# A change to a kernel

A Trainium2 kernel in raw Bass. Each change is traced through the code before it is run; then its result is given, and at the end why.

## The inputs

From the reference program:

~~~python
kernel_name = 'mk_prb_d1_jaxref_r4_2d5e0e'
~~~

The reference program's inputs, by name, type and shape:

~~~text
L0_attn_x: float32 [2, 2048, 512]
L0_attn_Wq: float32 [16, 32, 32]
L0_attn_Wdkv: float32 [16, 128, 32]
L0_attn_Wuk: float32 [16, 128, 32]
L0_attn_Wuv: float32 [16, 128, 32]
L0_attn_ln_g: float32 [16, 128]
L0_attn_ln_b: float32 [16, 128]
L0_attn_Wo_h: float32 [16, 32, 32]
L0_attn_Wo: float32 [512, 512]
L0_attn_bo: float32 [512]
L0_ffn_gate_w: float32 [512, 8]
L0_ffn_gate_b: float32 [8]
L0_ffn_expert_w: float32 [8, 512, 512]
L0_ffn_expert_b: float32 [8, 512]
~~~

## The kernel

This version passes the check below. Parts that the changes do not touch are left out, as marked.

~~~python
import numpy as np
import concourse.bass as bass
from concourse import mybir
from contextlib import ExitStack
def layer_kernel(nc, x, Wq, Wdkv, Wuk, Wuv, ln_g, ln_b, Wo_h, Wo, bo,
                 gate_w, gate_b, expert_w, expert_b, out):
    f32, f16, u32, i32 = mybir.dt.float32, mybir.dt.float16, mybir.dt.uint32, mybir.dt.int32
    ALU, ACT, AX = mybir.AluOpType, mybir.ActivationFunctionType, mybir.AxisListType.X
    ds = bass.ds
    B, S, E = x.shape
    H, L, HD = Wdkv.shape
    NE = gate_w.shape[1]
    P = 128
    KB = E // P
    HK = P // HD
    CH = 512
    CT = CH // P
    NC = S // CH
    ST = S // P
    BH = B * H
    V1 = HD + 1
    SCALE = 1.0 / float(L) ** 0.5
    WS = 256.0
    TOP = 2
    NT = B * ST
    PT = -(-(NT * TOP + NE - 1) // 2) * 2
    MS = 64.0
    AHEAD_G = 4
    LOWEST = -3.0e38
    FAR = 32768.0
    EPS = 1e-5
    q_dram = nc.dram_tensor("q_pieces", (2, BH * HD, S), f16, kind="Internal").ap()
    k_dram = nc.dram_tensor("k_pieces", (2, BH * HD, S), f16, kind="Internal").ap()
    v_dram = nc.dram_tensor("v_rows", (BH, P, ST, V1), f32, kind="Internal").ap()
    xn_dram = nc.dram_tensor("xn_rows", (NT * P, 2 * E), f16, kind="Internal").ap()
    id_dram = nc.dram_tensor("token_of_place", (P * PT, 1), u32, kind="Internal").ap()
    y_dram = nc.dram_tensor("expert_rows", (PT * P, E), f32, kind="Internal").ap()
    ctx = ExitStack()
    with ctx:
        def sb(name, shape, dt):
            return ctx.enter_context(nc.sbuf_tensor(name, shape, dt))
        def sem(name):
            return ctx.enter_context(nc.semaphore(name))
# ... lines 44 to 50 left out
        bv_bc = sb("bv_bc", [P, E], f32)
        ident = sb("ident", [P, P], f32)
        ident16 = sb("ident16", [P, P], f16)
        tri = sb("tri", [P, P], f32)
# ... lines 55 to 58 left out
        eps = sb("eps", [P, 1], f32)
        ws_col = sb("ws_col", [P, 1], f32)
        deny = sb("deny", [P, P], f16)
        later = sb("later", [P, 2, 2 * P], f16)
        iota = sb("iota", [P, PT], f32)
        chosen = sb("chosen", [P, TOP, NT, NE], f16)
        place = sb("place", [P, TOP, NT], u32)
        place_at = sb("place_at", [P, TOP, NT], u32)
# ... lines 67 to 69 left out
        token_id = sb("token_id", [P, NT], u32)
        cur = sb("cur", [P, 2 * TOP], u32)
        cur_id = sb("cur_id", [P, AHEAD_G], u32)
        ids = sb("ids", [P, PT], u32)
        x_g0 = sb("x_g0", [P, 2 * E], f16)
        def carve(arena):
            at = [0]
            def take(n, dt=f32):
                w = n if dt == f32 else n // 2
                a = arena[:, at[0]:at[0] + w]
                at[0] += w
                assert at[0] <= arena.shape[1], at[0]
                return a if dt == f32 else a.bitcast(dt)
            return take
# ... lines 84 to 126 left out
        probs = [tB(2 * CH) for _ in range(4)]
        q_st = [tB(S, f16) for _ in range(2)]
        k_st = [tB(S, f16) for _ in range(2)]
        v_sb = [tB(ST * V1).rearrange("p (j f) -> p j f", j=ST) for _ in range(2)]
        ot = [tB(CH) for _ in range(2)]
        PMS = 6
        pm = sb("pm", [P, NC, CT, PMS], f32)
        mx = sb("mx", [P, NC, CT], f32)
        mx16 = sb("mx16", [P, NC, CT], f16)
        half_b = sb("half_b", [P, CT, V1], f32)
# ... lines 137 to 154 left out
        acc = [tD(E) for _ in range(B)]
        y_g = [[tD(E) for _ in range(TOP)] for _ in range(B)]
        x_g = [x_g0[:, :]] + [y_g[q // 2][q % 2].bitcast(f16) for q in range(1, AHEAD_G)]
        junk = bv_bc[:, :].rearrange("p (r c) -> p r c", r=CT)
        PS = ctx.enter_context(nc.psum_tensor("PS", [P, 8, CH], f32))
        s = {n: sem(n) for n in (
            "eb_done w_in wqo_in g_in wo_in gate_in bias_in boc_done bob_ps bob_done zeroed consts wc_ps wc_done gw_done fold_ps fold_done bk_ps bk_done bv_ps bv_done "
            "wot_ps wot_done comb_ps comb_hi comb_done gates_done dve0 "
            "bd_done x_in0 x_in1 stage_in0 stage_in1 stage_free pool_link mv_done sd4_done xn_done xh_done xl_done tp_ps "
            "xt_done y_ps q_ps g_ps prod_done var_done sd_done rs_done xr_done tr2_ps xrt_done qh_done ql_done "
            "k_ps kh_done kl_done vv_ps v_done lg_done dve_rows dve_gates x_out0 x_out1 q_out0 q_out1 k_out0 k_out1 v_out0 v_out1 "
            "ld0 ld1 b_zero s1_ps s1_done mx_done m_ps m_done s2_ps exp_done pv_done ot_done tr_ps norm_done dveB "
            "counted cnt_ps cnt_done placed dveR id_zero id_done ids_in "
            "cur_done xg_in0 xg_in1 xg_in2 xg_in3 gt_ps gT_done z_ps half_done y_done y_st0 y_st1 "
            "xc_in0 xc_in1 o_hi_done o_lo_done otp_ps oT_done proj_ps yg_in0 yg_in1 gather_at acc_done out_done0 out_done1 dveE dve_z"
        ).split()}
        def linker(engine, semaphore, base=0):
            n = [0]
            def link(ins):
                n[0] += 1
                ins.then_inc(semaphore, 1)
                engine.wait_ge(semaphore, count(base + n[0]))
            return link, n
        START = 4
        FROM_ZERO = ("id_zero", "id_done", "ids_in", "xg_in0", "xg_in1", "xg_in2", "xg_in3",
                     "yg_in0", "yg_in1")
        def count(n):
            return n + START
        def start(engine, part):
            for semaphore in [s[name] for name in s if name not in FROM_ZERO][part::5]:
                engine.sem_inc(semaphore, START)
        def wait_stored(engine):
            for h in range(2):
                engine.wait_ge(s[f"q_out{h}"], count(16 * 2 * B * NC))
                engine.wait_ge(s[f"k_out{h}"], count(16 * 2 * B * NC))
                engine.wait_ge(s[f"x_out{h}"], count(16 * B * NC))
                engine.wait_ge(s[f"v_out{h}"], count(16 * NC))
# ... lines 192 to 200 left out
        PER_IT = B * CT
        def ahead_tile(i, p, o, more):
            q = p + o
            if q < 0 or (q >= PER_IT and not more):
                return None
            ii = i + q // PER_IT
            q %= PER_IT
            return ii * PER_IT + q, q // CT, q % CT, ii
        def run_tiles(engine, step):
            for p in range(-ROWS_AHEAD, 0):
                step(0, p, True)
            with engine.Fori(0, NC - 1) as i:
                for p in range(PER_IT):
                    step(i, p, True)
            for p in range(PER_IT):
                step(NC - 1, p, False)
        QUERIES_AHEAD, TURN_AHEAD, ROWS_AHEAD = 2, 3, 4
# ... lines 218 to 229 left out
        UNITS = head_units()
        NU = len(UNITS)
        LAST = {max(k for k, un in enumerate(UNITS) if un[0] == c): c for c in range(NC)}
        FIRST = {min(k for k, un in enumerate(UNITS) if un[0] == c): c for c in range(NC)}
        PIECES = [(i, p, min(CH, P * (i + 1) - CH * p)) for i in range(ST) for p in range(i // CT + 1)]
        NP_ = len(PIECES)
        PV_LAG = 2
        S1_FROM = 5
        LEAD = range(PV_LAG + 1)
        SPAN = range(PV_LAG + 1, 2 * NU + PV_LAG + 1)
        EARLY = NP_ - 2 * S1_FROM
        def slot_pieces(k):
            if k < S1_FROM:
                return [(0, EARLY + 2 * k), (0, EARLY + 2 * k + 1)]
            return [(1, 2 * (k - S1_FROM)), (1, 2 * (k - S1_FROM) + 1)]
        CHUNK_END = {max(n for n, pc in enumerate(PIECES) if pc[0] // CT == c): c for c in range(NC)}
        def slot_max_rows(k):
            done = slot_pieces(k - 1) if k else []
            return [(ahead, CHUNK_END[n]) for ahead, n in done if n in CHUNK_END]
        assert 2 * (NU - S1_FROM) == EARLY and (NP_ - 1) // 2 * 2 + 1 == NP_ - 1
        def free_bank(kk):
            return 7 - UNITS[(kk - PV_LAG) % NU][0] % 2
        @block.sync
        def _(sp):
            start(sp, 0)
# ... lines 255 to 264 left out
            def step(i, p, more):
                at = ahead_tile(i, p, 1, more)
                if at:
                    n, u, tl, ii = at
                    sp.wait_ge(s["stage_free"], count(n - 1))
                    sp.dma_start(stage[tl % 2], ew_v[:, ds(ii * B + u, 1), tl, :].rearrange("p e o -> p (e o)")
                                 ).then_inc(s[f"stage_in{tl % 2}"], 16)
                at = ahead_tile(i, p, ROWS_AHEAD - 1, more)
                if at and at[2] == CT - 1 and more:
                    n, u, tl, ii = at
                    sp.wait_ge(s["xn_done"], count(n + 1))
                    sp.dma_start(x_in[u], x_v[u][:, ds((ii + 1) * CT, CT), :]).then_inc(s[f"x_in{u}"], 16)
                at = ahead_tile(i, p, 0, more)
                if at and at[2] % 2:
                    n, u, tl, ii = at
                    h = tl // 2
                    sp.wait_ge(s["kl_done"], count(n + 1))
                    for z, a in enumerate((k_hi, k_lo)):
                        sp.dma_start(k_v[z][u][:, :, ds(ii * CH + h * 2 * P, 2 * P)],
                                     a[:, :, h * 2 * P:(h + 1) * 2 * P]).then_inc(s[f"k_out{h}"], 16)
                    if tl == CT - 1:
                        sp.wait_ge(s["v_done"], count(n + 1))
                        sp.dma_start(v_v[u][:, :, ds(ii * (CT * V1), CT * V1)],
                                     v_st[u].rearrange("p h t f -> p h (t f)")).then_inc(s[f"v_out{u}"], 16)
                at = ahead_tile(i, p, ROWS_AHEAD, more)
                if at and at[2] % 2:
                    n, u, tl, ii = at
                    h = tl // 2
                    sp.wait_ge(s["xl_done"], count(n + 1))
                    sp.dma_start(xn_v[u][:, ds(ii * CT + h * 2, 2), :],
                                 x16[:, h * 2:h * 2 + 2].rearrange("p t z c -> p t (z c)")).then_inc(s[f"x_out{h}"], 16)
                at = ahead_tile(i, p, QUERIES_AHEAD, more)
                if at and at[2] % 2:
                    n, u, tl, ii = at
                    h = tl // 2
                    sp.wait_ge(s["ql_done"], count(n + 1))
                    for z, a in enumerate((q_hi, q_lo)):
                        sp.dma_start(q_v[z][u][:, :, ds(ii * CH + h * 2 * P, 2 * P)],
                                     a[:, :, h * 2 * P:(h + 1) * 2 * P]).then_inc(s[f"q_out{h}"], 16)
            run_tiles(sp, step)
            wait_stored(sp)
            def load_head(bh, u):
                for st, dram, order in ((q_st[u], q_dram, (0, 0, 1)), (k_st[u], k_dram, (0, 1, 0))):
                    for g, z in enumerate(order):
                        sp.dma_start(st[HD * g:HD * (g + 1), :], dram[z][ds(bh * HD, HD), :]).then_inc(s[f"ld{u}"], 16)
                sp.dma_start(v_sb[u], v_dram[ds(bh, 1), :, :, :].rearrange("o r j f -> (o r) j f")).then_inc(s[f"ld{u}"], 16)
            sp.wait_ge(s["stage_free"], count(NT))
            load_head(0, 0)
            load_head(1, 1)
            with sp.Fori(0, BH // 2 - 1) as it:
                for u in range(2):
                    sp.wait_ge(s["pv_done"], count(NU * (it * 2 + u + 1)))
                    load_head(it * 2 + u + 2, u)
            with sp.Fori(0, PT // 2) as i:
                for u in range(2):
                    sp.wait_ge(s["y_done"], count(i * 2 + u + 1))
                    sp.dma_start(y_dram[ds((i * 2 + u) * P, P), :], y_sb[u]).then_inc(s[f"y_st{u}"], 16)
            def residual(i, u):
                sp.dma_start(xc[u], xc_v[u][ds(i, 1), :, :].rearrange("t p d -> (t p) d")).then_inc(s[f"xc_in{u}"], 16)
            def result(i, u):
                sp.wait_ge(s["acc_done"], count(i * B + u + 1))
                sp.dma_start(out_v[u][ds(i, 1), :, :].rearrange("t p d -> (t p) d"), acc[u]).then_inc(s[f"out_done{u}"], 16)
            for u in range(B):
                residual(0, u)
# ... lines 329 to 337 left out
        def _(pool):
# ... lines 339 to 365 left out
            g.affine_select(out=deny[:], in_=deny[:], compare_op=ALU.not_equal, fill=FAR, base=0,
                            pattern=[[-1, P]], channel_multiplier=1)
            g.affine_select(out=later[:], in_=later[:], compare_op=ALU.is_ge, fill=-FAR, base=0,
                            pattern=[[-P, 2], [1, 2 * P]], channel_multiplier=-1).then_inc(s["consts"], 1)
            base = _n[0]
            def step(i, p, more):
                at = ahead_tile(i, p, 0, more)
                if at:
                    n, u, tl, ii = at
                    lnk, cnt = linker(pool, s["pool_link"], n + base)
                    w = stage[tl % 2]
                    pool.wait_ge(s[f"stage_in{tl % 2}"], count((ii * (PER_IT // 2) + u * (CT // 2) + tl // 2 + 1) * 16))
                    hi = w_hi[:, ds(ii * B + u, 1), tl * E:(tl + 1) * E].rearrange("p e c -> p (e c)")
                    lo = w_lo[:, ds(ii * B + u, 1), tl * E:(tl + 1) * E].rearrange("p e c -> p (e c)")
                    g.tensor_tensor(hi, w, ws_col[:].to_broadcast([P, E]), ALU.mult)
                    lnk(g.tensor_tensor(w, w, ws_col[:].to_broadcast([P, E]), ALU.mult))
                    g.tensor_tensor(lo, w, hi, ALU.subtract).then_inc(s["stage_free"], 1)
                    assert cnt[0] == 1
                at = ahead_tile(i, p, QUERIES_AHEAD, more)
                if at:
                    n, u, tl, ii = at
                    pool.wait_ge(s["rs_done"], count(n + 1))
                    pool.wait_ge(s["tr2_ps"], count(n - 1))
                    g.tensor_tensor(xr[tl % 2].rearrange("p (h d) -> p h d", h=H), xn[:, tl, :].rearrange("p (h d) -> p h d", h=H),
                                    rs[tl % 2][:].unsqueeze(2).to_broadcast([P, H, HD]), ALU.mult).then_inc(s["xr_done"], 1)
            assert CT == KB
            run_tiles(pool, step)
            pool.dma_start(id_dram.rearrange("(p t) o -> p (t o)", p=P), zero_ids[:]).then_inc(s["id_zero"], 16)
            pool.wait_ge(s["id_zero"], 16)
            pool.wait_ge(s["placed"], count(1))
            with pool.Fori(0, NT) as i:
                g.tensor_copy(cur[:, 0:TOP], place_at[:, :, ds(i, 1)].rearrange("p k o -> p (k o)"))
                g.tensor_copy(cur_id[:, 0:1], token_id[:, ds(i, 1)])
                g.drain()
                for k in range(TOP):
                    g.indirect_dma_start(out=id_dram, out_offset=bass.IndirectOffsetOnAxis(ap=cur[:, k:k + 1], axis=0),
                                         in_=cur_id[:, 0:1], in_offset=None).then_inc(s["id_done"], 16)
                pool.wait_ge(s["id_done"], (i + 1) * (16 * TOP))
            pool.wait_ge(s["id_done"], 16 * TOP * NT)
            pool.dma_start(ids[:], id_dram.rearrange("(p t) o -> p (t o)", p=P)).then_inc(s["ids_in"], 16)
            pool.wait_ge(s["ids_in"], 16)
            def gathers(i, first):
                for q in range(AHEAD_G):
                    n = i * AHEAD_G + q
                    if first and q == 1:
                        pool.wait_ge(s["norm_done"], count(NC * BH))
                    pool.wait_ge(s["gt_ps"], count(n - AHEAD_G + 1))
                    g.tensor_copy(cur_id[:, q:q + 1], ids[:, ds(n, 1)]).then_inc(s["cur_done"], 1)
                    pool.wait_ge(s["cur_done"], count(n + 1))
                    pool.sem_inc(s["gather_at"], 1)
                    g.indirect_dma_start(out=x_g[q], out_offset=None, in_=xn_dram,
                                         in_offset=bass.IndirectOffsetOnAxis(ap=cur_id[:, q:q + 1], axis=0)
                                         ).then_inc(s[f"xg_in{q}"], 16)
# ... lines 419 to 436 left out
        def _(act):
# ... lines 438 to 456 left out
            def spread(chunk):
                act.wait_ge(s["mv_done"], count(chunk + 1))
                a.activation(sd4[:], mv[:, :, 1], ACT.Sqrt, bias=eps[:]).then_inc(s["sd4_done"], 1)
            def step(i, p, more):
# ... lines 461 to 501 left out
                if at:
                    n, u, tl, ii = at
                    act.wait_ge(s["var_done"], count(n + 1))
                    act.wait_ge(s["rs_done"], count(n - 1))
                    a.activation(sd[tl % 2][:], var[tl % 2][:], ACT.Sqrt, bias=eps[:], scale=1.0 / WS).then_inc(s["sd_done"], 1)
                at = ahead_tile(i, p, ROWS_AHEAD + 1, more)
                if at and at[2] == 0:
                    spread(at[3] * B + at[1])
            spread(0)
            run_tiles(act, step)
            def max_row(sh, w, c, bank):
                act.wait_ge(s["m_ps"], count(sh * NC + c + 1))
                a.activation(q_st[w][3 * HD:3 * HD + 1, c * CH:(c + 1) * CH], PS[3 * HD:3 * HD + 1, bank, :],
                             ACT.Copy).then_inc(s["m_done"], 1)
            def heads(it, more, span):
                for kk in span:
                    if kk < 2 * NU or more:
                        c, j, (wa, wb), off, _m = UNITS[kk % NU]
                        act.wait_ge(s["s2_ps"], count(it * (2 * NU) + kk + 1))
                        act.wait_ge(s["pv_done"], count(it * (2 * NU) + kk - 3))
                        z = PS[:, 2 + 2 * (kk % 2):4 + 2 * (kk % 2), :].rearrange("p a s -> p (a s)")
                        a.activation(probs[kk % 4][:, 0:off + wb], z[:, 0:off + wb], ACT.Exp,
                                     scale=SCALE).then_inc(s["exp_done"], 1)
                        u, k = divmod(kk, NU)
                        for ahead, cc in slot_max_rows(k):
                            if u + ahead < 2 or more:
                                max_row(it * 2 + u + ahead, (u + ahead) % 2, cc, free_bank(kk))
                    pk = kk - PV_LAG
                    if 0 <= pk < 2 * NU and pk % NU in LAST:
                        q = (pk // NU) * NC + LAST[pk % NU]
                        act.wait_ge(s["pv_done"], count(it * (2 * NU) + pk + 1))
                        act.wait_ge(s["tr_ps"], count(it * (2 * NC) + q - 1))
                        a.activation(ot[q % 2][0:2 * HD + V1, :], PS[0:2 * HD + V1, 6 + q % 2, :], ACT.Copy).then_inc(s["ot_done"], 1)
            for c in range(NC - 1):
                max_row(0, 0, c, 7)
            heads(0, True, LEAD)
            with act.Fori(0, BH // 2 - 1) as it:
                heads(it, True, SPAN)
            heads(BH // 2 - 1, False, SPAN)
            def turned(n, u):
                act.wait_ge(s["gt_ps"], count(n + 1))
                act.wait_ge(s["z_ps"], count(n - 1))
                a.activation(xg_T[u].rearrange("p z k c -> p (z k c)"),
                             PS[:, 4 + 2 * u:6 + 2 * u, :].rearrange("p z c -> p (z c)"), ACT.Copy).then_inc(s["gT_done"], 1)
            with act.Fori(0, PT // 2) as i:
                for u in range(2):
                    turned(i * 2 + u, u)
            def first_piece(i, u):
                n = i * B + u
                act.wait_ge(s["otp_ps"], count(n - 1))
                a.activation(o16[u][:, 0].rearrange("p (h d) -> p h d", h=H),
                             attn[:, ds(i, 1), u * H:(u + 1) * H, :].rearrange("p t h d -> p (t h) d"),
                             ACT.Copy).then_inc(s["o_hi_done"], 1)
            def turned_heads(n, u):
                act.wait_ge(s["otp_ps"], count(n + 1))
                act.wait_ge(s["proj_ps"], count(n - 1))
                a.activation(oT[u].rearrange("p z k c -> p (z k c)"),
                             PS[:, 4 + 2 * u:6 + 2 * u, :].rearrange("p z c -> p (z c)"), ACT.Copy).then_inc(s["oT_done"], 1)
# ... lines 560 to 568 left out
        def _(dve):
# ... lines 570 to 585 left out
            def per_head(t):
                return t.rearrange("p (h d) -> p h d", h=H)
# ... lines 588 to 629 left out
            def step(i, p, more):
# ... lines 631 to 676 left out
                if at and at[2] == CT - 1:
                    lnk, cnt = linker(dve, s["dve_gates"], (ii * B + u) * 2)
                    dve.wait_ge(s["g_ps"], count(n + 1))
                    G = PS[:, 7, 0:CT * 2 * NE].rearrange("p (t z e) -> p t z e", t=CT, z=2)
# ... lines 681 to 738 left out
            for e in range(NE):
                lnk(v.scalar_tensor_tensor(out=r_exp, in0=iota[:], scalar=r_cum[:, e:e + 1], in1=r_exp,
                                           op0=ALU.is_ge, op1=ALU.add))
            v.tensor_scalar(expert_of[:], r_exp, float(NE - 1), None, ALU.min).then_inc(s["placed"], 1)
            dve.wait_ge(s["stage_free"], count(NT))
            wait_stored(dve)
            for w in range(2):
                v.memset(k_st[w][3 * HD:3 * HD + 1, :].bitcast(f32), float(np.full(2, -MS, np.float16).view(np.float32)[0]))
            v.memset(pm[:], LOWEST)
            v.memset(PS[:, 6:8, :], 0.0).then_inc(s["b_zero"], 1)
            dve.wait_ge(s["b_zero"], count(1))
            def piece(sh, n):
                i, p, w = PIECES[n]
                c, r = divmod(i, CT)
                seq = sh * NP_ + n
                dve.wait_ge(s["s1_ps"], count(seq + 1))
                bank = n % 2
                if p < i // CT:
                    ins = v.reduce_max(pm[:, c, r, p:p + 1], PS[:, bank, 0:w], AX)
                else:
                    v.reduce_max(pm[:, c, r, p:p + 1], PS[:, bank, 0:w - P + 1], AX)
                    ins = v.tensor_tensor_reduce(out=junk[:, r, :], in0=PS[:, bank, w - P:w], in1=tri[:], scale=1.0,
                                                 scalar=LOWEST, op0=ALU.add, op1=ALU.max,
                                                 accum_out=pm[:, c, r, PMS - 1:PMS])
                ins.then_inc(s["s1_done"], 1)
                if n in CHUNK_END:
                    dve.wait_ge(s["s1_done"], count(seq + 1))
                    v.reduce_max(mx[:, c, :], pm[:, c, :, :], AX).then_inc(s["mx_done"], 1)
                    dve.wait_ge(s["mx_done"], count((sh * NC + c) * 2 + 1))
                    v.tensor_scalar(mx16[:, c, :], mx[:, c, :], 1.0 / MS, None, ALU.mult).then_inc(s["mx_done"], 1)
            def norm(it, q):
                lnk, cnt = linker(dve, s["dveB"], (it * (2 * NC) + q) * 3)
                dve.wait_ge(s["tr_ps"], count(it * (2 * NC) + q + 1))
                T = PS[:, 6 + q % 2, 0:CT * (2 * HD + V1)].rearrange("p (t f) -> p t f", t=CT)
                dve.wait_ge(s["norm_done"], count(it * (2 * NC) + q))
                lnk(v.tensor_copy(half_b[:], T[:, :, 2 * HD:2 * HD + V1]))
                lnk(v.tensor_tensor(whole[:], T[:, :, 0:V1], half_b[:], ALU.add))
                lnk(v.reciprocal(rden[:], whole[:, :, HD:V1]))
                u, c = divmod(q, NC)
                v.tensor_tensor(attn[:, CT * c:CT * (c + 1), ds(it * 2 + u, 1), :].rearrange("p t o d -> p t (o d)"),
                                whole[:, :, 0:HD], rden[:].to_broadcast([P, CT, HD]), ALU.mult).then_inc(s["norm_done"], 1)
            def heads(it, more, span):
                for kk in span:
                    u, k = divmod(kk, NU)
                    if kk < 2 * NU or more:
                        for ahead, n in slot_pieces(k):
                            if u + ahead < 2 or more:
                                piece(it * 2 + u + ahead, n)
                    pk = kk - PV_LAG - 1
                    if pk >= 0 and pk % NU in LAST:
                        norm(it, (pk // NU) * NC + LAST[pk % NU])
            for n in range(EARLY):
                piece(0, n)
            heads(0, True, LEAD)
# ... lines 793 to 808 left out
            def second_piece(i, u):
                n = i * B + u
                dve.wait_ge(s["o_hi_done"], count(n + 1))
                v.tensor_tensor(o16[u][:, 1].rearrange("p (h d) -> p h d", h=H),
                                attn[:, ds(i, 1), u * H:(u + 1) * H, :].rearrange("p t h d -> p (t h) d"),
                                o16[u][:, 0].rearrange("p (h d) -> p h d", h=H), ALU.subtract).then_inc(s["o_lo_done"], 1)
# ... lines 815 to 833 left out
        def _(pe):
# ... lines 835 to 929 left out
            t.matmul(PS[:, 7, 0:NT * NE], upper[:], r_m16, start=True, stop=True)
            t.matmul(PS[:, 7, NT * NE:2 * NT * NE], ones16, r_m16, start=True, stop=True).then_inc(s["cnt_ps"], 1)
            pe.wait_ge(s["cnt_done"], count(1))
            pe.wait_ge(s["b_zero"], count(1))
            def piece(sh, w, n, first):
                i, p, wd = PIECES[n]
                if not (first and n < 2):
                    pe.wait_ge(s["s1_done"], count(sh * NP_ + n - 1))
                t.matmul(PS[:, n % 2, 0:wd], q_st[w][0:3 * HD, i * P:(i + 1) * P], k_st[w][0:3 * HD, p * CH:p * CH + wd],
                         start=True, stop=True).then_inc(s["s1_ps"], 1)
            def max_row(sh, w, c, normed, bank, copied):
                pe.wait_ge(s["mx_done"], count((sh * NC + c + 1) * 2))
                pe.wait_ge(s["ot_done"], count(copied))
                pe.wait_ge(s["norm_done"], count(normed))
                pe.wait_ge(s["m_done"], count(sh * NC + c))
                for r in range(CT):
                    last = t.matmul(PS[3 * HD:3 * HD + 1, bank, r * P:(r + 1) * P], mx16[:, c, r:r + 1], ident16[:],
                                    start=True, stop=True)
                last.then_inc(s["m_ps"], 1)
            def heads(it, more, span):
                made = 0
                rows = 0
                for kk in span:
                    u, k = divmod(kk, NU)
                    if kk < 2 * NU or more:
                        c, j, wds, off, diag = UNITS[k]
                        pe.wait_ge(s["exp_done"], count(it * (2 * NU) + kk - 1))
                        if k in FIRST:
                            pe.wait_ge(s["m_done"], count((it * 2 + u) * NC + c + 1))
                        z = PS[:, 2 + 2 * (kk % 2):4 + 2 * (kk % 2), :].rearrange("p a s -> p (a s)")
                        beside = [(ahead, n) for ahead, n in slot_pieces(k) if u + ahead < 2 or more]
                        if k == S1_FROM and beside:
                            pe.wait_ge(s[f"ld{1 - u}"], count((it + 1 + u) * LOADS))
                        for a in range(2):
                            at = a * off
                            last = t.matmul(z[:, at:at + wds[a]], k_st[u % 2][0:3 * HD + 1, (j + a) * P:(j + a + 1) * P],
                                            q_st[u % 2][0:3 * HD + 1, (c + 1) * CH - wds[a]:(c + 1) * CH],
                                            start=True, stop=not diag)
                            if diag:
                                wm = 2 * P if (c, j, a) == (0, 0, 1) else P
                                last = t.matmul(z[:, at:at + wm], deny[:], later[:, int(wm > P), 0:wm], start=False, stop=True)
                            if a == 0 and beside:
                                ahead, n = beside[0]
                                piece(it * 2 + u + ahead, (u + ahead) % 2, n, False)
                        last.then_inc(s["s2_ps"], 1)
                    else:
                        beside = []
                    pk = kk - PV_LAG
                    piece_first = 0 <= pk and (pk < 2 * NU or more) and pk % NU in FIRST
                    if beside and piece_first:
                        ahead, n = beside[1]
                        piece(it * 2 + u + ahead, (u + ahead) % 2, n, False)
                    if 0 <= pk and (pk < 2 * NU or more):
                        pu, p_ = divmod(pk, NU)
                        c, j, wds, off, _m = UNITS[p_]
                        pe.wait_ge(s["exp_done"], count(it * (2 * NU) + pk + 1))
                        if p_ in FIRST:
                            pe.wait_ge(s["norm_done"], count(it * (2 * NC) + pu * NC + c - 1))
                            pe.wait_ge(s["m_done"], count(it * (2 * NC) + NC - 1 + rows))
                        for a in range(2):
                            rows_ = slice(2 * HD * a, 2 * HD * a + V1)
                            last = t.matmul(PS[rows_, 6 + c % 2, CH - wds[a]:CH], v_sb[pu % 2][:, j + a, :],
                                            probs[pk % 4][:, a * off:a * off + wds[a]],
                                            start=p_ in FIRST, stop=p_ in LAST)
                        last.then_inc(s["pv_done"], 1)
                    if beside and not piece_first:
                        ahead, n = beside[1]
                        piece(it * 2 + u + ahead, (u + ahead) % 2, n, False)
                    if kk < 2 * NU or more:
                        for ahead, cc in slot_max_rows(k):
                            if u + ahead < 2 or more:
                                max_row(it * 2 + u + ahead, (u + ahead) % 2, cc, it * (2 * NC) + made, free_bank(kk),
                                        it * (2 * NC) + (pk // NU) * NC + UNITS[pk % NU][0])
                                rows += 1
                    tk = kk - PV_LAG - 1
                    if tk >= 0 and tk % NU in LAST:
                        q = (tk // NU) * NC + LAST[tk % NU]
                        pe.wait_ge(s["ot_done"], count(it * (2 * NC) + q + 1))
                        pe.wait_ge(s["m_done"], count(it * (2 * NC) + NC - 1 + rows))
                        for r in range(CT):
                            W_ = 2 * HD + V1
                            last = t.transpose(PS[:, 6 + q % 2, r * W_:(r + 1) * W_], ot[q % 2][0:W_, r * P:(r + 1) * P], ident[0:W_, 0:W_])
                        last.then_inc(s["tr_ps"], 1)
                        made += 1
            LOADS = 7 * 16
            pe.wait_ge(s["ld0"], count(LOADS))
            for n in range(EARLY):
                piece(0, 0, n, True)
                if n in CHUNK_END:
                    max_row(0, 0, CHUNK_END[n], 0, 7, 0)
            heads(0, True, LEAD)
            with pe.Fori(0, BH // 2 - 1) as it:
                heads(it, True, SPAN)
            heads(BH // 2 - 1, False, SPAN)
            pe.wait_ge(s["norm_done"], count(NC * BH))
            def turn(n, i, q):
                u = q % 2
# ... lines 1027 to 1079 left out
_INS = ["x", "Wq", "Wdkv", "Wuk", "Wuv", "ln_g", "ln_b", "Wo_h", "Wo", "bo", "gate_w", "gate_b", "expert_w", "expert_b"]
def kernel(L0_attn_x, L0_attn_Wq, L0_attn_Wdkv, L0_attn_Wuk, L0_attn_Wuv, L0_attn_ln_g, L0_attn_ln_b, L0_attn_Wo_h,
# ... lines 1082 to 1090 left out
    for name, value in zip(_INS, given):
        a = _np.ascontiguousarray(value)
        arrays[f"in_{name}"] = a
        args.append(nc.dram_tensor(f"in_{name}", a.shape, _mybir.dt.from_np(a.dtype), kind="ExternalInput").ap())
    out = nc.dram_tensor("out_0", tuple(L0_attn_x.shape), _mybir.dt.float32, kind="ExternalOutput").ap()
# ... lines 1096 to 1099 left out
~~~

## The check

Each version is built for the chip and then run in the instruction-level simulator with its race detector on. The run must end, and the outputs must be finite and agree with the reference within bounds. A version can fail by a data race, a semaphore race, a deadlock, NaN or inf, wrong values, a read of memory that it has not written, or a refusal by the build. The simulator fills memory that was never written with NaN and refuses most reads of bytes that still belong to an earlier tile. The race detector takes semaphore waits and drains, with what follows from them, as order. Queue order serves between TensorE's matmuls and transposes, except in the row-tile case below; on another engine it does not order a compute instruction's write after an earlier compute instruction's read, whatever the distance. It also counts as data races, when nothing orders them, two engines on one PSUM bank and 32-partition quadrant, reads included; two matmuls from different row tiles of one tiling mode into one bank and quadrant; and two Pool instructions in which different Q7 cores both read or both write the same 16 partitions, the cores being counted from each operand's start partition. A wait on an engine's compute instruction covers its earlier compute instructions. Most reads of SBUF or PSUM bytes last written under another tensor's name are refused, padding included.

## Change 1, to the kernel above

~~~diff
--- before.py
+++ after.py
@@ -59,7 +59,7 @@
         eps = sb("eps", [P, 1], f32)
         ws_col = sb("ws_col", [P, 1], f32)
         deny = sb("deny", [P, P], f16)
-        later = sb("later", [P, 2, 2 * P], f16)
+        later = sb("later", [P, P], f16)
         iota = sb("iota", [P, PT], f32)
         chosen = sb("chosen", [P, TOP, NT, NE], f16)
         place = sb("place", [P, TOP, NT], u32)
@@ -129,7 +129,7 @@
         k_st = [tB(S, f16) for _ in range(2)]
         v_sb = [tB(ST * V1).rearrange("p (j f) -> p j f", j=ST) for _ in range(2)]
         ot = [tB(CH) for _ in range(2)]
-        PMS = 6
+        PMS = NC
         pm = sb("pm", [P, NC, CT, PMS], f32)
         mx = sb("mx", [P, NC, CT], f32)
         mx16 = sb("mx16", [P, NC, CT], f16)
@@ -155,7 +155,6 @@
         acc = [tD(E) for _ in range(B)]
         y_g = [[tD(E) for _ in range(TOP)] for _ in range(B)]
         x_g = [x_g0[:, :]] + [y_g[q // 2][q % 2].bitcast(f16) for q in range(1, AHEAD_G)]
-        junk = bv_bc[:, :].rearrange("p (r c) -> p r c", r=CT)
         PS = ctx.enter_context(nc.psum_tensor("PS", [P, 8, CH], f32))
         s = {n: sem(n) for n in (
             "eb_done w_in wqo_in g_in wo_in gate_in bias_in boc_done bob_ps bob_done zeroed consts wc_ps wc_done gw_done fold_ps fold_done bk_ps bk_done bv_ps bv_done "
@@ -163,7 +162,8 @@
             "bd_done x_in0 x_in1 stage_in0 stage_in1 stage_free pool_link mv_done sd4_done xn_done xh_done xl_done tp_ps "
             "xt_done y_ps q_ps g_ps prod_done var_done sd_done rs_done xr_done tr2_ps xrt_done qh_done ql_done "
             "k_ps kh_done kl_done vv_ps v_done lg_done dve_rows dve_gates x_out0 x_out1 q_out0 q_out1 k_out0 k_out1 v_out0 v_out1 "
-            "ld0 ld1 b_zero s1_ps s1_done mx_done m_ps m_done s2_ps exp_done pv_done ot_done tr_ps norm_done dveB "
+            "ld0 ld1 b_zero s1_ps s1_done mx_done small_at m16_done row_in0 row_in1 row_in2 row_in3 s2_ps exp_done mask_at mask_done "
+            "pv_done ot_done tr_ps halves_done norm_done dveB "
             "counted cnt_ps cnt_done placed dveR id_zero id_done ids_in "
             "cur_done xg_in0 xg_in1 xg_in2 xg_in3 gt_ps gT_done z_ps half_done y_done y_st0 y_st1 "
             "xc_in0 xc_in1 o_hi_done o_lo_done otp_ps oT_done proj_ps yg_in0 yg_in1 gather_at acc_done out_done0 out_done1 dveE dve_z"
@@ -234,21 +234,20 @@
         PIECES = [(i, p, min(CH, P * (i + 1) - CH * p)) for i in range(ST) for p in range(i // CT + 1)]
         NP_ = len(PIECES)
         PV_LAG = 2
-        S1_FROM = 5
-        LEAD = range(PV_LAG + 1)
-        SPAN = range(PV_LAG + 1, 2 * NU + PV_LAG + 1)
+        S1_FROM = 8
+        LEAD = range(PV_LAG + 2)
+        SPAN = range(PV_LAG + 2, 2 * NU + PV_LAG + 2)
         EARLY = NP_ - 2 * S1_FROM
+        DIAG = {k: d for d, k in enumerate(k for k, un in enumerate(UNITS) if un[4])}
+        ND = len(DIAG)
         def slot_pieces(k):
             if k < S1_FROM:
                 return [(0, EARLY + 2 * k), (0, EARLY + 2 * k + 1)]
             return [(1, 2 * (k - S1_FROM)), (1, 2 * (k - S1_FROM) + 1)]
         CHUNK_END = {max(n for n, pc in enumerate(PIECES) if pc[0] // CT == c): c for c in range(NC)}
-        def slot_max_rows(k):
-            done = slot_pieces(k - 1) if k else []
-            return [(ahead, CHUNK_END[n]) for ahead, n in done if n in CHUNK_END]
+        def slot_chunks(k):
+            return [(ahead, CHUNK_END[n]) for ahead, n in slot_pieces(k) if n in CHUNK_END]
         assert 2 * (NU - S1_FROM) == EARLY and (NP_ - 1) // 2 * 2 + 1 == NP_ - 1
-        def free_bank(kk):
-            return 7 - UNITS[(kk - PV_LAG) % NU][0] % 2
         @block.sync
         def _(sp):
             start(sp, 0)
@@ -308,13 +307,33 @@
                     for g, z in enumerate(order):
                         sp.dma_start(st[HD * g:HD * (g + 1), :], dram[z][ds(bh * HD, HD), :]).then_inc(s[f"ld{u}"], 16)
                 sp.dma_start(v_sb[u], v_dram[ds(bh, 1), :, :, :].rearrange("o r j f -> (o r) j f")).then_inc(s[f"ld{u}"], 16)
+            def max_row(sh, w, c):
+                sp.wait_ge(s["m16_done"], count(sh * NC + c + 1))
+                with nc.allow_non_contiguous_dma(reason="a column of maxima becomes a row"):
+                    for r in range(CT):
+                        sp.dma_start(q_st[w][3 * HD:3 * HD + 1, c * CH + r * P:c * CH + (r + 1) * P],
+                                     mx16[:, c, r:r + 1]).then_inc(s[f"row_in{c}"], 16)
+            def head_moves(sh, u, loads, more):
+                max_row(sh, u, 2)
+                if loads:
+                    sp.wait_ge(s["pv_done"], count(NU * sh))
+                    load_head(sh + 1, 1 - u)
+                max_row(sh, u, 3)
+                if more:
+                    max_row(sh + 1, 1 - u, 0)
+                    max_row(sh + 1, 1 - u, 1)
             sp.wait_ge(s["stage_free"], count(NT))
             load_head(0, 0)
             load_head(1, 1)
-            with sp.Fori(0, BH // 2 - 1) as it:
+            max_row(0, 0, 0)
+            max_row(0, 0, 1)
+            for u in range(2):
+                head_moves(u, u, u > 0, True)
+            with sp.Fori(1, BH // 2 - 1) as it:
                 for u in range(2):
-                    sp.wait_ge(s["pv_done"], count(NU * (it * 2 + u + 1)))
-                    load_head(it * 2 + u + 2, u)
+                    head_moves(it * 2 + u, u, True, True)
+            head_moves(BH - 2, 0, True, True)
+            head_moves(BH - 1, 1, False, False)
             with sp.Fori(0, PT // 2) as i:
                 for u in range(2):
                     sp.wait_ge(s["y_done"], count(i * 2 + u + 1))
@@ -366,7 +385,7 @@
             g.affine_select(out=deny[:], in_=deny[:], compare_op=ALU.not_equal, fill=FAR, base=0,
                             pattern=[[-1, P]], channel_multiplier=1)
             g.affine_select(out=later[:], in_=later[:], compare_op=ALU.is_ge, fill=-FAR, base=0,
-                            pattern=[[-P, 2], [1, 2 * P]], channel_multiplier=-1).then_inc(s["consts"], 1)
+                            pattern=[[-1, P]], channel_multiplier=1).then_inc(s["consts"], 1)
             base = _n[0]
             def step(i, p, more):
                 at = ahead_tile(i, p, 0, more)
@@ -393,16 +412,46 @@
             pool.dma_start(id_dram.rearrange("(p t) o -> p (t o)", p=P), zero_ids[:]).then_inc(s["id_zero"], 16)
             pool.wait_ge(s["id_zero"], 16)
             pool.wait_ge(s["placed"], count(1))
-            with pool.Fori(0, NT) as i:
-                g.tensor_copy(cur[:, 0:TOP], place_at[:, :, ds(i, 1)].rearrange("p k o -> p (k o)"))
-                g.tensor_copy(cur_id[:, 0:1], token_id[:, ds(i, 1)])
-                g.drain()
-                for k in range(TOP):
-                    g.indirect_dma_start(out=id_dram, out_offset=bass.IndirectOffsetOnAxis(ap=cur[:, k:k + 1], axis=0),
-                                         in_=cur_id[:, 0:1], in_offset=None).then_inc(s["id_done"], 16)
-                pool.wait_ge(s["id_done"], (i + 1) * (16 * TOP))
+            def write_id(n):
+                k, i = n % TOP, n // TOP
+                g.indirect_dma_start(out=id_dram, out_offset=bass.IndirectOffsetOnAxis(ap=place_at[:, k, i:i + 1], axis=0),
+                                     in_=token_id[:, i:i + 1], in_offset=None).then_inc(s["id_done"], 16)
+            def small_max(sh, c):
+                pool.wait_ge(s["mx_done"], count(sh * NC + c + 1))
+                pool.wait_ge(s[f"row_in{c}"], count(sh * 16 * CT))
+                pool.sem_inc(s["small_at"], 1)
+                g.tensor_scalar(mx16[:, c, :], mx[:, c, :], 1.0 / MS, None, ALU.mult).then_inc(s["m16_done"], 1)
+            nought = g.to_reg(0.0)
+            def mask(it, kk):
+                c, j, _w, off, _m = UNITS[kk % NU]
+                pool.wait_ge(s["exp_done"], count(it * (2 * NU) + kk + 1))
+                pool.sem_inc(s["mask_at"], 1)
+                both = probs[kk % 4][:, 0:2 * off].rearrange("p (a s) -> p a s", a=2)
+                wm, step = (2 * P, -P) if (c, j) == (0, 0) else (P, 0)
+                g.affine_select(out=both[:, :, 0:wm], in_=both[:, :, 0:wm], compare_op=ALU.is_ge, fill=nought, base=0,
+                                pattern=[[step, 2], [1, wm]], channel_multiplier=-1).then_inc(s["mask_done"], 1)
+            def heads(it, more, span, ids_from):
+                for n, kk in enumerate(span):
+                    if kk < 2 * NU or more:
+                        u, k = divmod(kk, NU)
+                        if k in DIAG:
+                            mask(it, kk)
+                        for ahead, c in slot_chunks(k):
+                            if u + ahead < 2 or more:
+                                small_max(it * 2 + u + ahead, c)
+                    if ids_from is not None and ids_from + n < TOP * NT:
+                        write_id(ids_from + n)
+            for c in range(NC - 1):
+                small_max(0, c)
+            heads(0, True, LEAD, None)
+            heads(0, True, SPAN, 0)
+            heads(1, True, SPAN, len(SPAN))
+            assert 2 * len(SPAN) >= TOP * NT
             pool.wait_ge(s["id_done"], 16 * TOP * NT)
             pool.dma_start(ids[:], id_dram.rearrange("(p t) o -> p (t o)", p=P)).then_inc(s["ids_in"], 16)
+            with pool.Fori(2, BH // 2 - 1) as it:
+                heads(it, True, SPAN, None)
+            heads(BH // 2 - 1, False, SPAN, None)
             pool.wait_ge(s["ids_in"], 16)
             def gathers(i, first):
                 for q in range(AHEAD_G):
@@ -509,10 +558,6 @@
                     spread(at[3] * B + at[1])
             spread(0)
             run_tiles(act, step)
-            def max_row(sh, w, c, bank):
-                act.wait_ge(s["m_ps"], count(sh * NC + c + 1))
-                a.activation(q_st[w][3 * HD:3 * HD + 1, c * CH:(c + 1) * CH], PS[3 * HD:3 * HD + 1, bank, :],
-                             ACT.Copy).then_inc(s["m_done"], 1)
             def heads(it, more, span):
                 for kk in span:
                     if kk < 2 * NU or more:
@@ -522,18 +567,19 @@
                         z = PS[:, 2 + 2 * (kk % 2):4 + 2 * (kk % 2), :].rearrange("p a s -> p (a s)")
                         a.activation(probs[kk % 4][:, 0:off + wb], z[:, 0:off + wb], ACT.Exp,
                                      scale=SCALE).then_inc(s["exp_done"], 1)
-                        u, k = divmod(kk, NU)
-                        for ahead, cc in slot_max_rows(k):
-                            if u + ahead < 2 or more:
-                                max_row(it * 2 + u + ahead, (u + ahead) % 2, cc, free_bank(kk))
                     pk = kk - PV_LAG
-                    if 0 <= pk < 2 * NU and pk % NU in LAST:
+                    if 0 <= pk and (pk < 2 * NU or more) and pk % NU in LAST:
                         q = (pk // NU) * NC + LAST[pk % NU]
                         act.wait_ge(s["pv_done"], count(it * (2 * NU) + pk + 1))
                         act.wait_ge(s["tr_ps"], count(it * (2 * NC) + q - 1))
                         a.activation(ot[q % 2][0:2 * HD + V1, :], PS[0:2 * HD + V1, 6 + q % 2, :], ACT.Copy).then_inc(s["ot_done"], 1)
-            for c in range(NC - 1):
-                max_row(0, 0, c, 7)
+                    hk = kk - PV_LAG - 2
+                    if hk >= 0 and hk % NU in LAST:
+                        q = (hk // NU) * NC + LAST[hk % NU]
+                        act.wait_ge(s["tr_ps"], count(it * (2 * NC) + q + 1))
+                        act.wait_ge(s["norm_done"], count(it * (2 * NC) + q))
+                        T = PS[:, 6 + q % 2, 0:CT * (2 * HD + V1)].rearrange("p (t f) -> p t f", t=CT)
+                        a.activation(half_b[:], T[:, :, 2 * HD:2 * HD + V1], ACT.Copy).then_inc(s["halves_done"], 1)
             heads(0, True, LEAD)
             with act.Fori(0, BH // 2 - 1) as it:
                 heads(it, True, SPAN)
@@ -750,28 +796,18 @@
             def piece(sh, n):
                 i, p, w = PIECES[n]
                 c, r = divmod(i, CT)
-                seq = sh * NP_ + n
-                dve.wait_ge(s["s1_ps"], count(seq + 1))
-                bank = n % 2
-                if p < i // CT:
-                    ins = v.reduce_max(pm[:, c, r, p:p + 1], PS[:, bank, 0:w], AX)
-                else:
-                    v.reduce_max(pm[:, c, r, p:p + 1], PS[:, bank, 0:w - P + 1], AX)
-                    ins = v.tensor_tensor_reduce(out=junk[:, r, :], in0=PS[:, bank, w - P:w], in1=tri[:], scale=1.0,
-                                                 scalar=LOWEST, op0=ALU.add, op1=ALU.max,
-                                                 accum_out=pm[:, c, r, PMS - 1:PMS])
-                ins.then_inc(s["s1_done"], 1)
+                dve.wait_ge(s["s1_ps"], count(sh * NP_ + n + 1))
+                v.reduce_max(pm[:, c, r, p:p + 1], PS[:, n % 2, 0:w], AX).then_inc(s["s1_done"], 1)
                 if n in CHUNK_END:
-                    dve.wait_ge(s["s1_done"], count(seq + 1))
+                    dve.wait_ge(s["s1_done"], count(sh * NP_ + n + 1))
+                    dve.wait_ge(s["m16_done"], count(sh * NC + c + 1 - NC))
                     v.reduce_max(mx[:, c, :], pm[:, c, :, :], AX).then_inc(s["mx_done"], 1)
-                    dve.wait_ge(s["mx_done"], count((sh * NC + c) * 2 + 1))
-                    v.tensor_scalar(mx16[:, c, :], mx[:, c, :], 1.0 / MS, None, ALU.mult).then_inc(s["mx_done"], 1)
             def norm(it, q):
-                lnk, cnt = linker(dve, s["dveB"], (it * (2 * NC) + q) * 3)
+                lnk, cnt = linker(dve, s["dveB"], (it * (2 * NC) + q) * 2)
                 dve.wait_ge(s["tr_ps"], count(it * (2 * NC) + q + 1))
+                dve.wait_ge(s["halves_done"], count(it * (2 * NC) + q + 1))
                 T = PS[:, 6 + q % 2, 0:CT * (2 * HD + V1)].rearrange("p (t f) -> p t f", t=CT)
                 dve.wait_ge(s["norm_done"], count(it * (2 * NC) + q))
-                lnk(v.tensor_copy(half_b[:], T[:, :, 2 * HD:2 * HD + V1]))
                 lnk(v.tensor_tensor(whole[:], T[:, :, 0:V1], half_b[:], ALU.add))
                 lnk(v.reciprocal(rden[:], whole[:, :, HD:V1]))
                 u, c = divmod(q, NC)
@@ -784,9 +820,9 @@
                         for ahead, n in slot_pieces(k):
                             if u + ahead < 2 or more:
                                 piece(it * 2 + u + ahead, n)
-                    pk = kk - PV_LAG - 1
-                    if pk >= 0 and pk % NU in LAST:
-                        norm(it, (pk // NU) * NC + LAST[pk % NU])
+                    hk = kk - PV_LAG - 2
+                    if hk >= 0 and hk % NU in LAST:
+                        norm(it, (hk // NU) * NC + LAST[hk % NU])
             for n in range(EARLY):
                 piece(0, n)
             heads(0, True, LEAD)
@@ -935,88 +971,64 @@
                 i, p, wd = PIECES[n]
                 if not (first and n < 2):
                     pe.wait_ge(s["s1_done"], count(sh * NP_ + n - 1))
-                t.matmul(PS[:, n % 2, 0:wd], q_st[w][0:3 * HD, i * P:(i + 1) * P], k_st[w][0:3 * HD, p * CH:p * CH + wd],
-                         start=True, stop=True).then_inc(s["s1_ps"], 1)
-            def max_row(sh, w, c, normed, bank, copied):
-                pe.wait_ge(s["mx_done"], count((sh * NC + c + 1) * 2))
-                pe.wait_ge(s["ot_done"], count(copied))
-                pe.wait_ge(s["norm_done"], count(normed))
-                pe.wait_ge(s["m_done"], count(sh * NC + c))
-                for r in range(CT):
-                    last = t.matmul(PS[3 * HD:3 * HD + 1, bank, r * P:(r + 1) * P], mx16[:, c, r:r + 1], ident16[:],
-                                    start=True, stop=True)
-                last.then_inc(s["m_ps"], 1)
+                diag = p == i // CT
+                last = t.matmul(PS[:, n % 2, 0:wd], q_st[w][0:3 * HD, i * P:(i + 1) * P], k_st[w][0:3 * HD, p * CH:p * CH + wd],
+                                start=True, stop=not diag)
+                if diag:
+                    last = t.matmul(PS[:, n % 2, wd - P:wd], deny[:], later[:], start=False, stop=True)
+                last.then_inc(s["s1_ps"], 1)
             def heads(it, more, span):
-                made = 0
-                rows = 0
                 for kk in span:
                     u, k = divmod(kk, NU)
+                    beside = []
                     if kk < 2 * NU or more:
-                        c, j, wds, off, diag = UNITS[k]
+                        c, j, wds, off, _m = UNITS[k]
                         pe.wait_ge(s["exp_done"], count(it * (2 * NU) + kk - 1))
                         if k in FIRST:
-                            pe.wait_ge(s["m_done"], count((it * 2 + u) * NC + c + 1))
+                            pe.wait_ge(s[f"row_in{c}"], count((it * 2 + u + 1) * 16 * CT))
                         z = PS[:, 2 + 2 * (kk % 2):4 + 2 * (kk % 2), :].rearrange("p a s -> p (a s)")
                         beside = [(ahead, n) for ahead, n in slot_pieces(k) if u + ahead < 2 or more]
                         if k == S1_FROM and beside:
                             pe.wait_ge(s[f"ld{1 - u}"], count((it + 1 + u) * LOADS))
                         for a in range(2):
-                            at = a * off
-                            last = t.matmul(z[:, at:at + wds[a]], k_st[u % 2][0:3 * HD + 1, (j + a) * P:(j + a + 1) * P],
+                            last = t.matmul(z[:, a * off:a * off + wds[a]], k_st[u % 2][0:3 * HD + 1, (j + a) * P:(j + a + 1) * P],
                                             q_st[u % 2][0:3 * HD + 1, (c + 1) * CH - wds[a]:(c + 1) * CH],
-                                            start=True, stop=not diag)
-                            if diag:
-                                wm = 2 * P if (c, j, a) == (0, 0, 1) else P
-                                last = t.matmul(z[:, at:at + wm], deny[:], later[:, int(wm > P), 0:wm], start=False, stop=True)
+                                            start=True, stop=True)
                             if a == 0 and beside:
                                 ahead, n = beside[0]
                                 piece(it * 2 + u + ahead, (u + ahead) % 2, n, False)
                         last.then_inc(s["s2_ps"], 1)
-                    else:
-                        beside = []
                     pk = kk - PV_LAG
-                    piece_first = 0 <= pk and (pk < 2 * NU or more) and pk % NU in FIRST
-                    if beside and piece_first:
-                        ahead, n = beside[1]
-                        piece(it * 2 + u + ahead, (u + ahead) % 2, n, False)
                     if 0 <= pk and (pk < 2 * NU or more):
                         pu, p_ = divmod(pk, NU)
                         c, j, wds, off, _m = UNITS[p_]
-                        pe.wait_ge(s["exp_done"], count(it * (2 * NU) + pk + 1))
+                        if p_ in DIAG:
+                            pe.wait_ge(s["mask_done"], count((it * 2 + pu) * ND + DIAG[p_] + 1))
+                        else:
+                            pe.wait_ge(s["exp_done"], count(it * (2 * NU) + pk + 1))
                         if p_ in FIRST:
                             pe.wait_ge(s["norm_done"], count(it * (2 * NC) + pu * NC + c - 1))
-                            pe.wait_ge(s["m_done"], count(it * (2 * NC) + NC - 1 + rows))
                         for a in range(2):
                             rows_ = slice(2 * HD * a, 2 * HD * a + V1)
                             last = t.matmul(PS[rows_, 6 + c % 2, CH - wds[a]:CH], v_sb[pu % 2][:, j + a, :],
                                             probs[pk % 4][:, a * off:a * off + wds[a]],
                                             start=p_ in FIRST, stop=p_ in LAST)
                         last.then_inc(s["pv_done"], 1)
-                    if beside and not piece_first:
+                    if beside:
                         ahead, n = beside[1]
                         piece(it * 2 + u + ahead, (u + ahead) % 2, n, False)
-                    if kk < 2 * NU or more:
-                        for ahead, cc in slot_max_rows(k):
-                            if u + ahead < 2 or more:
-                                max_row(it * 2 + u + ahead, (u + ahead) % 2, cc, it * (2 * NC) + made, free_bank(kk),
-                                        it * (2 * NC) + (pk // NU) * NC + UNITS[pk % NU][0])
-                                rows += 1
                     tk = kk - PV_LAG - 1
                     if tk >= 0 and tk % NU in LAST:
                         q = (tk // NU) * NC + LAST[tk % NU]
                         pe.wait_ge(s["ot_done"], count(it * (2 * NC) + q + 1))
-                        pe.wait_ge(s["m_done"], count(it * (2 * NC) + NC - 1 + rows))
                         for r in range(CT):
                             W_ = 2 * HD + V1
                             last = t.transpose(PS[:, 6 + q % 2, r * W_:(r + 1) * W_], ot[q % 2][0:W_, r * P:(r + 1) * P], ident[0:W_, 0:W_])
                         last.then_inc(s["tr_ps"], 1)
-                        made += 1
             LOADS = 7 * 16
             pe.wait_ge(s["ld0"], count(LOADS))
             for n in range(EARLY):
                 piece(0, 0, n, True)
-                if n in CHUNK_END:
-                    max_row(0, 0, CHUNK_END[n], 0, 7, 0)
             heads(0, True, LEAD)
             with pe.Fori(0, BH // 2 - 1) as it:
                 heads(it, True, SPAN)
~~~

### Trace

1. Hunks in order.
- `later` becomes `[P, P]`; `PMS = NC`; `junk` goes.
- Semaphores: `m_ps` and `m_done` out; `small_at m16_done row_in0..3 mask_at mask_done halves_done` in.
- `S1_FROM = 8`; `LEAD` and `SPAN` shift by one slot; `DIAG`, `ND`, `slot_chunks` are new.
- Sync: `max_row` as four DMAs into row `3 * HD` of `q_st`; `head_moves` orders rows and loads.
- Pool: `later` pattern; scatters `write_id` read `place_at`/`token_id` directly; `small_max` writes `mx16`; `mask` edits `probs`.
- ACT: row copies go; `half_b` copied from banks 6/7.
- DVE: `piece` is a single `reduce_max`; `norm` has two links.
- PE: the S1 diagonal gets a `deny`/`later` matmul; `max_row` and score masking go; PV waits on `mask_done` or `exp_done`.

2. Sizes. `row_in{c}` and `max_row(..., 3)` need NC = 4, so ST = 16 and NP_ = 4·(1+2+3+4) = 40. EARLY = 40 − 16 = 24. The assert needs 2·(NU − 8) = 24, so NU = 20, the same NU that the old S1_FROM of 5 needed (30 = 30). `CHUNK_END` = {3:0, 11:1, 23:2, 39:3}. Early pieces 0–23 finish chunks 0–2. Slot 7 ends 39; slots 9, 13 and 19 end pieces 3, 11 and 23 of the next head. `pm` needs p up to 3, so 4 columns suffice, and unused ones keep the LOWEST memset.

3. S1 mask. `later[p, col]` keeps where p − col ≥ 0, else −FAR. `deny` is FAR on the diagonal, so the product is −2^30 where key column > query row. The block `wd - P:wd` is the diagonal, as wd = P·(i%4+1). The first matmul starts over `0:wd` and the second accumulates with `start=False` on written columns. `later` is still filled by the Pool before `consts`; its first fill is left out and is not guessed at.

4. Probability mask. With off equal to the first width, the `off + wb` range ACT writes is gapless. Normal diagonal units keep col − p ≥ 0; unit (0, 0) has a second half of col − 128 − p ≥ 0 over 256 columns, the geometry of the old `later[:, 1]`. An exp of a future score precedes the mask, so could inf enter? A scaled gap near 88 would be needed with normalised queries. No printed line forces that.

5. `probs` ordering. ACT exp(kk) → `exp_done` → Pool mask → `mask_done` → PE PV → `pv_done`. Exp kk+4 waits `count(kk+4-3)`, which is PV kk done, after mask kk. Diagonal PV waits `(it*2+pu)*ND + DIAG[p_] + 1`; masks run in kk order, and pu = 2 for pk 40 and 41 continues the count. No overlap is left.

6. `mx`/`mx16`/row. DVE rewrites `mx[:, c]` only after `m16_done ≥ count(sh*4+c+1-4)`, the previous head's Pool read. Pool rewrites `mx16[:, c]` after `row_in{c} ≥ count(sh*64)`, all four DMAs of the previous head. The row DMA follows `m16_done`. PE reads row 96 at FIRST after `count((sh+1)*64)`, the full total, so in-flight partial counts cannot satisfy it. The Trainium skill's DMA page warns about two DMAs sharing a semaphore; only the full sum is awaited, and the next head's DMAs are issued after that sum has been awaited by Pool.
Can the row of head sh overwrite the row PE still reads for head sh−2? Its maximum came from pieces PE ran after those scores, and that chain is waited through.

7. Row DMA legality. Destination `[1, 128]` f16, source `[128, 1]`; both take partitions from dim 0, 128 elements each, with a non-contiguity permit. Whether the builder wants equal shapes rather than equal counts is not settled by any printed line. This remains the main build risk.

8. Sync order by hand. Loads 0 and 1; rows (0,0), (0,1); then `head_moves(0,0,False)`: rows (0,2), (0,3), (1,0), (1,1). Head 1: row (1,2), wait `pv_done ≥ count(20)`, load head 2 into buffer 0, row (1,3), rows (2,0), (2,1). Loop 1..14 covers heads 2–29, then 30 with load 31, then 31 without. The load wait is met at PE slot 1 of head sh, which needs only row 0, already sent. PE wants `ld` at slot 8. Row 3 comes from slot 7; ascending chunks put its first use near slot 12 (`head_units` is left out; the norm counts require ascending chunks). No cycle.

9. Pool versus PE. PE slot kk needs mask kk−2. Pool ahead of it holds `small_max` of earlier slots, whose pieces PE issued in those slots and DVE takes before any norm. The last trip passes `more=False`, so head 32 is never asked for. PE, DVE and Pool use the same `u + ahead < 2 or more`.

10. Shifted windows. LEAD 0–3, SPAN 4–43. PE tk: 0 in LEAD, 1–40 in SPAN; 40 % 20 = 0 is not in LAST. hk: 0–39. ACT's pk reaches 41, which is LAST of chunk 0 of the next pair, q = 8; the added `more` guard stops it at the end, and LEAD does q = 0 at kk = 3. Each chunk is copied once.

11. Banks 6/7. Halves: ACT waits `tr_ps q+1` and `norm_done q`, so `half_b` is free; DVE waits `halves_done q+1` before touching the bank, so ACT and DVE reads do not meet. PV of chunk c waits norms through c−2. Tightest: chunk 1 of the next head at slot 24, with chunk 3's norm at slot 23, halves at slot 23 and transposes at slot 22. Ordered, no cycle. The removed `m_done` waits before PV and before the transposes only guarded the removed row matmuls in these banks. `dveB` base times 2 matches two links.

12. Identity scatters. 64 scatters (n%2, n//2) over two 40-slot spans cover all. `place_at` is read after `placed`, whose increment is on a later DVE instruction. `token_id` was formerly copied by Pool first; its writer is left out, but Pool's `pool_link` self-waits and `placed` come after setup. The old code already kept two scatters in flight; the only wait here is the total 16·64, followed by the `ids` load.

13. Operands. Pool touches only SBUF, all from partition 0, so cores do not cross. `fill=nought` is a register holding zero, whose bits are zero under either type. Semaphores grow by seven from roughly 125, under the 256 on the core, of which some are reserved. SBUF shrinks.

14. Weighing. No fault follows from the printed lines. The riskiest new access is the row DMA into `q_st` row 96 with its column-to-row shape; its ordering closes on `row_in{c}` full counts and `m16_done`. Residual risk is a builder rule for that DMA or the register fill. The forecast is a pass.

Verdict before the run: it passes the check (chance of passing: 77 in 100).

### Result

The version passed the check. It also gave the right result on a Trainium2 chip.

## Why change 1 passed

A near version deadlocked:

~~~text
DeadlockException: Deadlock detected!
simulate(): machine quiescent with 14 timeline(s) still parked — deadlock:
  Core 0: PE waits for ACT, ACT waits for PE.
  The program has branches, so an instruction said to be still to come may never run.
  Core 0: PE is stuck at I-5791 (Matmult, kernel.py:1026): ot_done (Sem187) is 12 and must be >= 13. ACT I-2365 (Activation, kernel.py:575) adds 1 on each pass of its loop, and ACT is stuck in that loop at I-2337; 13 more instructions would add to it.
[cut]
~~~

From that version to this one:

~~~diff
--- before.py
+++ after.py
@@ -569,5 +569,5 @@
                                      scale=SCALE).then_inc(s["exp_done"], 1)
                     pk = kk - PV_LAG
-                    if 0 <= pk < 2 * NU and pk % NU in LAST:
+                    if 0 <= pk and (pk < 2 * NU or more) and pk % NU in LAST:
                         q = (pk // NU) * NC + LAST[pk % NU]
                         act.wait_ge(s["pv_done"], count(it * (2 * NU) + pk + 1))
~~~

The shifted windows could most easily have broken the `ot` handoff. `SPAN` is now 4 to 43, so ACT's `pk = kk - PV_LAG` runs 2 to 41. Unit 41 is unit 1 of the next pair, the end of chunk 0 (taking chunks of 2, 4, 6 and 8 units from the left-out `head_units`), so q = 8. PE transposes that chunk at `tk` = 1, the first slot of the next pass, waiting for `ot_done` at `count(it * 8 + 1)`. The guard `(pk < 2 * NU or more)` makes ACT copy q = 8 in the earlier pass. `LEAD` supplies q = 0 at kk = 3, and `more=False` stops an extra copy at the end.

The near version has `pk < 2 * NU`, which drops units 40 and 41. ACT then makes 1 + 7 = 8 copies before pass 1, so `ot_done` is 8 + START 4 = 12. PE needs `count(9)` = 13. Those are the message's numbers. ACT likely waits at kk = 5 for `s2_ps`, which PE cannot reach; the message does not name that wait.

In the kernel before the change `SPAN` began at 3 and pk ended at 40, which is not in `LAST`, so the bare bound was enough. The rule comes from the code: each awaited increment must have a producer that can run before the wait.

The trace in hindsight. Step 10 decided it: it found pk = 41, q = 8 and the guard, and that chunk 0's first copy is in `LEAD`. One step holds a false phrase. Step 9 says of the pieces "DVE takes before any norm"; DVE's `heads` puts only a slot's own pieces before that slot's norm. The norm at kk = 5 (hk = 1) precedes slot 7's pieces 38 and 39. No cycle follows, since that norm needs the transposes of PE slot 4 and ACT's copy of `half_b` at kk = 5, which needs nothing of PE beyond slot 5's scores. The semaphore total in step 13, "roughly 125", recounts to 120, giving 127.

The pass settles the column-to-row DMA shape and the register fill, both left open. Steps 4, 8, 10 and 11 rest on the left-out `head_units`; step 12 rests on left-out writers of `place_at` and `token_id`.

To carry over. When a software pipeline's lead or span is shifted by a slot, recompute on each engine the first and last index of every lagged stage, and check that a stage whose index crosses into the next pass still produces there what the consumer awaits at that pass's start.
